# A change to a kernel

A Trainium2 kernel in raw Bass. Each change is traced through the code before it is run; then its result is given, and at the end why.

## The inputs

From the reference program:

~~~python
kernel_name = 'mk_vit_tower_cls_d4_tok_img768_r4_22caa5'
~~~

The reference program's inputs, by name, type and shape:

~~~text
x: float32 [64, 3, 84, 84]
cls_tok: float32 [1, 1, 192]
L0_tok_conv_w: float32 [192, 3, 16, 16]
L0_tok_conv_b: float32 [192]
L0_tok_pos_table: float32 [1024, 192]
L0_attn_qA: float32 [192, 48]
L0_attn_qB: float32 [48, 192]
L0_attn_kA: float32 [192, 48]
L0_attn_kB: float32 [48, 192]
L0_attn_vA: float32 [192, 48]
L0_attn_vB: float32 [48, 192]
L0_attn_o_w: float32 [192, 192]
L0_ffn_gate_w: float32 [192, 32]
L0_ffn_gate_b: float32 [32]
L0_ffn_w1: float32 [32, 192, 768]
L0_ffn_b1: float32 [32, 768]
L0_ffn_w2: float32 [32, 768, 192]
L0_ffn_b2: float32 [32, 192]
L1_attn_qkv_w: float32 [2304, 192]
L1_attn_proj_w: float32 [192, 768]
L1_attn_proj_b: float32 [192]
L1_attn_tab_kv: float32 [30, 64]
L1_attn_tab_kh: float32 [30, 64]
L1_attn_tab_vv: float32 [30, 64]
L1_attn_tab_vh: float32 [30, 64]
L1_ffn_Wg: float32 [192, 8]
L1_ffn_W1: float32 [8, 192, 768]
L1_ffn_b1: float32 [8, 768]
L1_ffn_W2: float32 [8, 768, 192]
L1_ffn_b2: float32 [8, 192]
L2_attn_qkv_w: float32 [576, 192]
L2_attn_proj_w: float32 [192, 192]
L2_attn_proj_b: float32 [192]
L2_attn_rand_matrix: float32 [12, 16, 32]
L2_ffn_ln1_g: float32 [192]
L2_ffn_ln1_b: float32 [192]
L2_ffn_in_w: float32 [576, 192]
L2_ffn_in_b: float32 [576]
L2_ffn_out_w: float32 [192, 192]
L2_ffn_out_b: float32 [192]
L2_ffn_mlp_w1: float32 [192, 768]
L2_ffn_mlp_b1: float32 [768]
L2_ffn_mlp_w2: float32 [768, 192]
L2_ffn_mlp_b2: float32 [192]
L2_ffn_ln2_g: float32 [192]
L2_ffn_ln2_b: float32 [192]
L2_ffn_gate_w: float32 [4, 192]
L2_ffn_gate_b: float32 [4]
L2_ffn_exp_w1: float32 [4, 192, 768]
L2_ffn_exp_b1: float32 [4, 768]
L2_ffn_exp_w2: float32 [4, 768, 192]
L2_ffn_exp_b2: float32 [4, 192]
L3_attn_Wq: float32 [192, 192]
L3_attn_bq: float32 [192]
L3_attn_Wk: float32 [192, 192]
L3_attn_bk: float32 [192]
L3_attn_Wv: float32 [192, 192]
L3_attn_bv: float32 [192]
L3_attn_Wo: float32 [192, 192]
L3_attn_bo: float32 [192]
L3_ffn_g1: float32 [192]
L3_ffn_b1: float32 [192]
L3_ffn_g2: float32 [192]
L3_ffn_b2: float32 [192]
L3_ffn_Wr: float32 [192]
L3_ffn_br: float32 []
L3_ffn_Wq: float32 [192, 192]
L3_ffn_bq: float32 [192]
L3_ffn_Wk: float32 [192, 192]
L3_ffn_bk: float32 [192]
L3_ffn_Wv: float32 [192, 192]
L3_ffn_bv: float32 [192]
L3_ffn_Wo: float32 [192, 192]
L3_ffn_bo: float32 [192]
L3_ffn_Wm: float32 [192, 192]
L3_ffn_bm: float32 [192]
L3_ffn_W1: float32 [192, 768]
L3_ffn_bf1: float32 [768]
L3_ffn_W2: float32 [768, 192]
L3_ffn_bf2: float32 [192]
~~~

## The kernel

This version passes the check below. Parts that the changes do not touch are left out, as marked.

~~~python
import numpy as np
import concourse.bass as bass
from concourse import mybir
from contextlib import ExitStack
F32 = mybir.dt.float32
F32R = mybir.dt.float32r
I32 = mybir.dt.int32
ALU = mybir.AluOpType
ACT = mybir.ActivationFunctionType
AX = mybir.AxisListType
D = 192
DA = 128
DB = D - DA
IMG, SLOT = 64, 26
SIDE = 5
TOK = IMG * SLOT
# ... lines 17 to 20 left out
BLOCKS = [(0, 3), (3, 3), (6, 3), (9, 4)]
# ... lines 22 to 31 left out
        self.sem, self.at = sem, at
class Attention:
    def __init__(self, dram, kind, H, d, G, qk, qcol, vcol, C, dve_steps, scale=1.0, bias=None, vb=None, ob=None,
                 no=2, R=96, NC=2, low_rank=False, mix=False):
        self.dram, self.kind, self.H, self.d, self.G = dram, kind, H, d, G
        self.qk, self.qcol, self.vcol, self.C, self.dve_steps = qk, qcol, vcol, C, dve_steps
        self.scale, self.bias, self.vb, self.ob, self.no = scale, bias, vb, ob, no
        self.no_q = 4 if kind in ("performer", "causal") else NC
        self.R, self.NC, self.HCH, self.low_rank, self.mix = R, NC, H // NC, low_rank, mix
# ... lines 41 to 64 left out
def vit_tower(nc, a, out, stop=99):
    ctx = ExitStack()
    def sb(name, shape, dt=F32, scope=None):
        return (scope or ctx).enter_context(nc.sbuf_tensor(name, shape, dt))
    def pb(name):
        return ctx.enter_context(nc.psum_tensor(name, [128, 512], F32))
    signals = {}
    def signal(name, start=START):
        signals[name] = Signal(ctx.enter_context(nc.semaphore(name)), start)
        return signals[name]
    with ctx:
        h_tok = sb("h_tok", [128, TILES, D])
        y_tok = sb("y_tok", [128, TILES, D])
        n_tok = sb("n_tok", [128, TILES, D])
# ... lines 79 to 97 left out
        AW, NARROW, MIXED_END = 5760, 2304, 3584
# ... lines 99 to 115 left out
        sb("cv_pad", [128, RAW_AT + AW + 3 * 256 + 5 * D - (PIX // 128) * (TOK + D) - TILES * D], scope=cv)
        conv_row = sb("conv_row", [1, TOK + D], scope=cv)
# ... lines 118 to 122 left out
        spare_low = sb("spare_low", [128, AW - NARROW], scope=nr)
        nr.close()
        at = ExitStack()
        wp_hi = sb("wp_hi", [128, AW], F32R, at)
        wp_lo = sb("wp_lo", [128, AW], F32R, at)
        xs = sb("xs", [128, 3, 2, 128], F32R, at)
# ... lines 129 to 134 left out
        q_t = sb("q_t", [128, 4 * 424], scope=at)
        k_t = sb("k_t", [128, 4, 416], scope=at)
        k_x = sb("k_x", [128, 12 * 416], scope=at)
        v_x = sb("v_x", [128, 2 * 768], scope=at)
        z_t = [sb(f"z_t{j}", [128, 12, SLOT], scope=at) for j in range(2)]
        p_t = [sb(f"p_t{j}", [128, 12, 32], scope=at) for j in range(2)]
        p_x = [sb(f"p_x{j}", [128, 12, 32], scope=at) for j in range(2)]
        o_f = sb("o_f", [128, 2 * 6 * 208], scope=at)
# ... lines 143 to 145 left out
        out_raw = o_f[:, 6 * 208:12 * 208][:, 0:6 * D]
# ... lines 147 to 151 left out
        x_f = sb("x_f", [128, 2, TOK], scope=dp)
# ... lines 153 to 169 left out
        pix_in = [ctx.enter_context(nc.semaphore(f"pix_in{c}")) for c in range(PIX // 128)]
        names = ["consts_in", "conv_in", "phase_done", "dve_step", "act_step", "pool_step",
                 "w_in0", "w_in1", "w_split", "h_full", "h_act", "h_split", "y_full", "y_used", "att_in",
                 "job_full", "job_used", "staged", "bd_zero", "bd_full", "bd_low", "qk_ready", "s_full", "s_used", "z_full", "p_full",
                 "px_full", "av_full", "av_used", "t_full", "t_used", "out_done", "bridge", "k_done",
                 "o_split", "it_dve", "holds", "root", "normed", "hi_full", "scale_full", "lo_full", "hi_step", "rel_table", "att_hi", "att_ready"]
        s = {n: signal(n) for n in names}
        route = {n: ctx.enter_context(nc.semaphore("route_" + n)) for n in
                 ("rows_clear", "tables", "counted", "ranked", "slots", "places", "rows_out", "x_turned", "x_kept", "up_full",
                  "hid_full", "h_turned", "h_kept", "y_full", "y_kept", "b_full", "b_used", "step")}
        mix = {n: ctx.enter_context(nc.semaphore("mix_" + n)) for n in
               ("early", "factors", "logits", "scores", "s_out", "s_in", "s_all", "ranked", "m_out", "m_all", "shares",
                "pooled", "raised", "added", "kept", "mixed", "step")}
        factors = {n: ctx.enter_context(nc.semaphore("factors_" + n)) for n in ("in", "out_in", "full", "moved")}
        wide_in = {n: ctx.enter_context(nc.semaphore("wide_" + n)) for n in
                   ("qkv", "out", "high", "low", "out_high", "out_ready")}
        tile = {n: ctx.enter_context(nc.semaphore("tile_" + n)) for n in ("updated", "stats", "mean")}
        made = {"updated": 0, "means": 0}
        v_clear = ctx.enter_context(nc.semaphore("v_clear"))
        clearings = [0]
        gate_w = ctx.enter_context(nc.semaphore("gate_w"))
        gates_so_far = [0]
        w_up_in = [ctx.enter_context(nc.semaphore(f"w_up_in{j}")) for j in range(4)]
        w_down_in = [ctx.enter_context(nc.semaphore(f"w_down_in{j}")) for j in range(4)]
        x_e_in = [ctx.enter_context(nc.semaphore(f"x_e_in{j}")) for j in range(PLACES // 4)]
        y_out = [ctx.enter_context(nc.semaphore(f"y_out{j}")) for j in range(4)]
        y_tok_in = [ctx.enter_context(nc.semaphore(f"y_tok_in{j}")) for j in range(4)]
        s["consts_in"].at = s["w_in0"].at = s["w_in1"].at = s["att_in"].at = s["out_done"].at = s["bridge"].at = 0
        s["phase_done"].at = s["conv_in"].at = 0
        phases = []
        def base(**adds):
            b = {k: signals[k].at for k in adds}
            for k, v in adds.items():
                signals[k].at += v
            return b
# ... lines 205 to 212 left out
        def beside(phase, *others):
            def in_turn(parts):
                def run_parts(eng):
                    for part in parts:
# ... lines 217 to 226 left out
        def conv_phase():
            b = base(job_full=TILES, job_used=TILES)
            before = claim("means")
            def tensor(pe):
# ... lines 231 to 243 left out
                def bias(t):
                    nc.tensor.matmul(bank[t % 8][:, 0:D], conv_row[0:1, 128 * t:128 * t + 128],
                                     conv_row[0:1, TOK:TOK + D], start=False, stop=True)\
# ... lines 247 to 260 left out
            def vector(dve):
# ... lines 262 to 264 left out
                for t in range(TILES):
# ... lines 266 to 268 left out
                    if t:
                        statistics(dve, h_tok, t - 1, s["job_used"].sem, b["job_used"] + t)
                    if t > 1:
                        mean_of(dve, t - 2, before)
                statistics(dve, h_tok, TILES - 1, s["job_used"].sem, b["job_used"] + TILES)
# ... lines 274 to 283 left out
        def norm_phase(src, dst, *others):
            b = base(dve_step=1, act_step=1, scale_full=1)
            means = made["means"]
            ON_DVE = 7
            def vector(dve):
                dve.wait_ge(s["act_step"].sem, b["act_step"] + 1)
                nc.vector.reciprocal(rstd[:, 2, :], rstd[:, 1, :]).then_inc(s["dve_step"].sem, 1)
                dve.wait_ge(s["dve_step"].sem, b["dve_step"] + 1)
                nc.vector.scalar_tensor_tensor(rstd[:, 3, :], mv[:, :, 0], -1.0, rstd[:, 2, :], ALU.mult,
                                               ALU.mult).then_inc(s["scale_full"].sem, 1)
                for t in range(ON_DVE):
                    nc.vector.tensor_scalar(dst[:, t, :], src[:, t, :], mv[:, t, 0:1], rstd[:, 2, t:t + 1],
                                            ALU.subtract, ALU.mult)
            def scalar(act):
                preload(ACT.Sqrt)
                act.wait_ge(tile["mean"], means)
                nc.scalar.activation(rstd[:, 1, :], mv[:, :, 1], ACT.Sqrt, bias=eps[:, 0:1]).then_inc(s["act_step"].sem, 1)
                act.wait_ge(s["scale_full"].sem, b["scale_full"] + 1)
                for t in range(ON_DVE, TILES):
                    nc.scalar.activation(dst[:, t, :], src[:, t, :], ACT.Identity, bias=rstd[:, 3, t:t + 1],
                                         scale=rstd[:, 2, t:t + 1])
            phases.append(beside(dict(vector=vector, scalar=scalar), *others))
# ... lines 306 to 325 left out
        def x_made(eng, at, cols):
            group = [128 * (t0 + n) >= cols for t0, n in TBLK].index(True)
            eng.wait_ge(s["lo_full"].sem, at + group + 1)
        def features_phase(src, *others, ln=None, norm_of=None, plain=False, keep=None, gate=None, clear=False, ahead_of="attention"):
# ... lines 330 to 461 left out
            def gpsimd(pool):
                if gate:
                    pool.wait_ge(gate_w, gate_at + 1)
                    nc.gpsimd.tensor_tensor(gw[:, :, g_n:2 * g_n], gate_raw, gw[:, :, 0:g_n].bitcast(F32),
                                            ALU.subtract).then_inc(gate_w, 1)
                if norm_of is not None:
                    pool.wait_ge(s["t_used"].sem, b["t_used"] + 1 + len(on_dve))
# ... lines 469 to 483 left out
        def five(o, wh, wl, xh, xl, xbt, w_first, start=True, stop=True):
            parts = [(wh[0], xh), (wh[0], xl), (wl[0], xh), (wh[1], xbt), (wl[1], xbt)]
# ... lines 486 to 489 left out
        def gates(E, g_col, gb_col, kind, plain=False):
            steps = {"softmax": 6, "top1": 10, "top2": 22}[kind]
            gates_in = gates_so_far[0]
            x_at = x_from["lo_full"]
# ... lines 494 to 499 left out
            G = gate[:, :, 0:E]
# ... lines 501 to 600 left out
        def expert_weights(E, dram, after, spread=False):
            b = base(w_split=4 * E, w_in0=16 * ((E + 1) // 2), w_in1=16 * (E // 2))
            def sync(sp):
                sp.wait_ge(s[after[0]].sem, after[1])
                for e in range(min(E, 2)):
                    sp.dma_start(raw[e][:, :], dram[e]).then_inc((s["w_in0"], s["w_in1"])[e].sem, 16)
            def gpsimd(pool):
                split_weights(pool, b, 0, 0, 0)
            r1 = raw[0][:, 0:2 * HID].rearrange("p (k n) -> p k n", k=2)
            r2 = raw[0][:, 2 * HID:RAW].rearrange("p (c n) -> p c n", c=HC)
            def high(act, part):
                act.wait_ge(s["w_in0"].sem, b["w_in0"] + 16)
                o, x = (w1_hi[0][:, :, :], r1) if part == 0 else (w2[0][:, :, 0:D], r2)
                nc.scalar.activation(o, x, ACT.Identity).then_inc(s["w_split"].sem, 1)
            def low(dve):
                dve.wait_ge(s["w_split"].sem, b["w_split"] + 2)
                nc.vector.tensor_tensor(w1_lo[0][:, :, :], r1, w1_hi[0][:, :, :].bitcast(F32), ALU.subtract)\
                    .then_inc(s["w_split"].sem, 1)
                nc.vector.tensor_tensor(w2[0][:, :, D:2 * D], r2, w2[0][:, :, 0:D].bitcast(F32), ALU.subtract)\
                    .then_inc(s["w_split"].sem, 1)
            if spread:
                return dict(sync=sync), dict(high=[lambda act: high(act, 0), lambda act: high(act, 1)], late=True), dict(b, low=low)
            return dict(sync=sync), dict(gpsimd=gpsimd), b
        def split_weights(pool, b, e, j, i, before_low=None):
# ... lines 625 to 629 left out
            nc.gpsimd.tensor_copy(w1_hi[j][:, :, :], r1).then_inc(s["w_split"].sem, 1)
            nc.gpsimd.tensor_copy(w2[j][:, :, 0:D], r2).then_inc(s["w_split"].sem, 1)
            if before_low:
                before_low()
            pool.wait_ge(s["w_split"].sem, b["w_split"] + 4 * e + 1)
            nc.gpsimd.tensor_tensor(w1_lo[j][:, :, :], r1, w1_hi[j][:, :, :].bitcast(F32),
                                    ALU.subtract).then_inc(s["w_split"].sem, 1)
            pool.wait_ge(s["w_split"].sem, b["w_split"] + 4 * e + 2)
            nc.gpsimd.tensor_tensor(w2[j][:, :, D:2 * D], r2, w2[j][:, :, 0:D].bitcast(F32),
                                    ALU.subtract).then_inc(s["w_split"].sem, 1)
        def experts_phase(E, dram, b1_col, b2_col, res, func, weights, gating=None, onto=None, stats_of=None):
            b = base(h_full=24 * E, h_act=24 * E, h_split=24 * E, y_full=TILES * (E + 1),
# ... lines 642 to 644 left out
            updated = claim("updated") if onto is not None else None
            before = claim("means") if stats_of is not None else None
            w_in = [s["w_in0"], s["w_in1"]]
            STEPS = 24 + TILES
            x_at = x_from["lo_full"]
# ... lines 650 to 662 left out
            def sync(sp):
                if E > 2:
                    with sp.Fori(0, E // 2 - 1) as i:
                        for j in range(2):
                            sp.wait_ge(s["w_split"].sem, b["w_split"] + 4 * (2 * i + j + 1))
                            sp.dma_start(raw[j][:, :], dram[bass.ds(2 * i + j + 2, 1)]
                                         .rearrange("o p n -> p (o n)")).then_inc(w_in[j].sem, 16)
            def gpsimd(pool):
                def next_weights(e, j, i):
                    pool.wait_ge(s["h_split"].sem, b["h_split"] + 24 * e + 12)
                    def before_low():
                        pool.wait_ge(s["h_split"].sem, b["h_split"] + 24 * e + 24)
                        hold(pool)
                    split_weights(pool, b, e + 1, j, i, before_low)
                if E > 1:
                    next_weights(0, 1, 0)
                    with pool.Fori(0, E // 2 - 1) as i:
                        for j in range(2):
                            next_weights(2 * i + 1 + j, j, i + 1)
            def tensor(pe):
                if gating:
                    gating["tensor"][0](pe)
                def second_biases():
                    if gating:
                        gating["tensor"][2](pe)
                    x_made(pe, x_at, TOK)
                    for t in range(TILES):
                        if t >= 4:
                            pe.wait_ge(s["y_used"].sem, b["y_used"] + t - 3)
                        if E == 1:
                            l, r = row[0:1, ROW_COLS["ones"]], row[0:1, ROW_COLS[b2_col]]
                        else:
                            l, r = gate_t[0:E, 128 * t:128 * t + 128], dat[0:E, DATA_COLS[b2_col]]
                        nc.tensor.matmul(bank[t % 4][:, 0:D], l, r, start=True, stop=True)\
                            .then_inc(s["y_full"].sem, 1)
                def up(e, j, k):
                    t0, nt = BLOCKS[k]
                    c = slice(128 * t0, 128 * (t0 + nt))
# ... lines 701 to 707 stand in the diff
                        five(o, [w1_hi[j][:, 0, mc], w1_hi[j][:, 1, mc]],
                             [w1_lo[j][:, 0, mc], w1_lo[j][:, 1, mc]],
                             xa_hi[:, c], xa_lo[:, c], xb[:, c], True).then_inc(s["h_full"].sem, 1)
                def down(e, j, k):
                    t0, nt = BLOCKS[k]
                    for t in range(nt):
                        n = TILES * (e + 1) + t0 + t
                        if t == 0:
# ... lines 716 to 725 left out
                def body(e, j, i):
                    pe.wait_ge(s["w_split"].sem, b["w_split"] + 4 * (e + 1) - (1 if is_first(e) else 0))
                    up(e, j, 0)
                    if is_first(e) and gating:
                        gating["tensor"][1](pe)
                    for k in range(1, 4):
                        up(e, j, k)
                        if is_first(e) and k == 1:
                            second_biases()
                            pe.wait_ge(s["w_split"].sem, b["w_split"] + 4)
# ... lines 736 to 738 left out
            def scalar(act):
                if gating:
                    gating["scalar"][0](act)
                preload(func)
                def body(e, j, i):
                    for k, (t0, nt) in enumerate(BLOCKS):
                        for m in range(HC):
# ... lines 746 to 751 left out
                            nc.scalar.activation(hid[(6 * k + m) % 3][:, 0:128 * nt],
                                                 bank[4 + (6 * k + m) % 4][:, 0:128 * nt], func,
                                                 bias=bias).then_inc(s["h_act"].sem, 1)
                        if gating and k == 0 and is_first(e):
                            gating["scalar"][1](act)
                over_experts(act, body)
            def vector(dve):
                if low_of_first is not None:
                    low_of_first(dve)
                if gating:
                    gating["vector"](dve)
                def add_second_biases():
                    for t in range(TILES):
                        dve.wait_ge(s["y_full"].sem, b["y_full"] + t + 1)
                        nc.vector.tensor_tensor(res[:, t, :], bank[t % 4][:, 0:D], res[:, t, :],
                                                ALU.add).then_inc(s["y_used"].sem, 1)
                def split(e, j, k):
                    t0, nt = BLOCKS[k]
                    w = 128 * nt
# ... lines 771 to 774 left out
                    for m in range(HC):
# ... lines 776 to 781 left out
                        nc.vector.tensor_tensor(hid_lo[k % 2][:, m, 0:w], h,
                                                hid_hi[k % 2][:, m, 0:w].bitcast(F32),
                                                ALU.subtract).then_inc(s["h_split"].sem, 1)
                def total(t):
                    done = s["y_used"].sem, b["y_used"] + TILES * E + t + 1
                    if onto is not None:
                        dve.wait_ge(*done)
                        nc.vector.tensor_tensor(onto[:, t, :], onto[:, t, :], res[:, t, :], ALU.add)\
                            .then_inc(tile["updated"], 1)
                        done = tile["updated"], updated + t + 1
                    if stats_of is not None:
                        statistics(dve, stats_of, t, *done)
                def gather(e, j, k):
                    last = isinstance(e, int) and e == E - 1
                    t0, nt = BLOCKS[k]
                    for t in range(t0, t0 + nt):
# ... lines 798 to 801 left out
                        nc.vector.scalar_tensor_tensor(res[:, t, :], o[:, 0:D], g, res[:, t, :], ALU.mult,
# ... lines 803 to 807 left out
                        nc.vector.scalar_tensor_tensor(res[:, t, :], o[:, D:2 * D], g, res[:, t, :], ALU.mult,
                                                       ALU.add).then_inc(s["y_used"].sem, 1)
                        if last and t and stats_of is not None:
                            mean_of(dve, t - 1, before)
                    if last and t == TILES - 1:
                        total(t)
                        if stats_of is not None:
                            mean_of(dve, t, before)
                def body(e, j, i):
                    split(e, j, 0)
                    for k in range(1, 4):
                        split(e, j, k)
                        if is_first(e) and k == 1:
                            add_second_biases()
                        gather(e, j, k - 1)
                    gather(e, j, 3)
                over_experts(dve, body, 1 if E > 2 else 0)
            phases.append(dict(tensor=tensor, scalar=scalar, vector=vector, gpsimd=gpsimd, sync=sync))
        def route_tables():
            def sync(sp):
# ... lines 828 to 834 stand in the diff
            upto = rp[:, 256:360].rearrange("p (e k) -> p e k", e=E)
            before = rp[:, 360:424].rearrange("p (e f) -> p e f", e=E)
            places = rp[0:1, 424:424 + E * N].rearrange("p (b e) -> p b e", e=E)
            chosen = gsc[:, 2, 0:TILES * E]
            c3 = chosen.rearrange("p (t e) -> p t e", e=E)
            inv = sml[:, 32:32 + TILES]
            rows_d, back_d = route_rows, route_back
            def sync(sp):
                sp.wait_ge(route["places"], 1)
                def of_expert(p):
                    e = sp.value_load(place[0:1, p:p + 1], min_val=0, max_val=E - 1)
                    return pack[bass.ds(e, 1)].rearrange("o p n -> p (o n)")
                def up_weights(p):
                    w, src = w_e[p % 4], of_expert(p)
                    sp.dma_start(w[:, 0:HID], src[:, 0:HID]).then_inc(w_up_in[p % 4], 16)
                    sp.dma_start(w[0:DB + 1, HID:2 * HID], src[0:DB + 1, HID:2 * HID]).then_inc(w_up_in[p % 4], 16)
                def down_weights(p):
                    w, src = w_e[p % 4], of_expert(p)
                    sp.dma_start(w[:, 2 * HID:RAW], src[:, 2 * HID:RAW]).then_inc(w_down_in[p % 4], 16)
                for p in range(3):
                    up_weights(p)
                    down_weights(p)
                sp.wait_ge(route["rows_out"], 16 * TILES)
                for q in range(N // 4):
                    sp.dma_start(x_in[:, 4 * q:4 * q + 4, :], rows_d[512 * q:512 * q + 512, :]
                                 .rearrange("(q p) n -> p q n", p=128)).then_inc(x_e_in[q], 16)
                    if q == 0:
                        up_weights(3)
                        down_weights(3)
                for p in range(4, N):
                    for ahead in range(p if p == 4 else p + 2, min(p + 3, N)):
                        sp.wait_ge(route["up_full"], 2 * (ahead - 4) + 2)
# ... lines 867 to 872 stand in the diff
                    sp.dma_start(y_tok[:, t0:t0 + nt, :], back_d[128 * t0:128 * (t0 + nt), :]
                                 .rearrange("(t p) d -> p t d", p=128)).then_inc(y_tok_in[q], 16)
            def gpsimd(pool):
                pool.wait_ge(route["rows_clear"], 16)
                pool.wait_ge(route["tables"], 32)
                pool.wait_ge(route["slots"], 1)
                for t in range(TILES):
                    nc.gpsimd.indirect_dma_start(rows_d[:, :], bass.IndirectOffsetOnAxis(slot[:, t:t + 1], 0),
                                                 x_ext[:, t, :], None).then_inc(route["rows_out"], 16)
                for p in range(N):
                    pool.wait_ge(route["y_kept"], p + 1)
                    pool.wait_ge(x_e_in[p // 4], 16)
                    nc.gpsimd.indirect_dma_start(
                        back_d[:, :], bass.IndirectOffsetOnAxis(x_in[:, p, D + 1:D + 2].bitcast(I32), 0),
                        y_e[p % 4][:, :], None).then_inc(y_out[p % 4], 16)
            def tensor(pe):
                gating["tensor"][0](pe)
# ... lines 890 to 897 left out
                gating["tensor"][1](pe)
                gating["tensor"][2](pe)
                for t in range(TILES):
                    if t >= 4:
                        pe.wait_ge(route["b_used"], t - 3)
                    nc.tensor.matmul(bank[4 + t % 4][:, 0:D], gate_t[0:E, 128 * t:128 * t + 128],
                                     dat[0:E, DATA_COLS[b2_col]], start=True, stop=True).then_inc(route["b_full"], 1)
# ... lines 905 to 1044 left out
        def quantise_phase(x):
# ... lines 1046 to 1072 left out
            phases.append(dict(tensor=tensor, vector=vector))
        mask_b = spare_low[:, 0:TOK]
        mask_row = wp_hi[0:1, MIXED_END:MIXED_END + TOK]
        bias_hi, bias_lo = (wp_hi[0:1, MIXED_END + TOK + D * j:MIXED_END + TOK + D * j + D] for j in range(2))
        KEEP = max(1, int(round(0.15 * SLOT)))
        turn_d = nc.dram_tensor("turn", (2, TOK), F32).ap()
        s_b = spare_low[:, TOK:2 * TOK]
        s_row = o_f[0:1, 0:TOK]
        shares = o_f[:, 4 * 416:6 * 416].rearrange("p (c n) -> p c n", c=2)
# ... lines 1082 to 1091 left out
        def on_all(k):
            line = turn_d[k:k + 1, :]
            return bass.AP(line.tensor, line.offset, [[0, 128], [1, TOK]])
        def attention_weights(cfg, after, parts=False, cleared=False):
            cols = 2 * cfg.C + (cfg.no + (2 if cfg.mix else 0)) * D
            low_rank = cfg.low_rank
            parts = parts or low_rank
            b = base(att_in=0 if low_rank else 16, att_hi=2 if parts else 1, att_ready=1, pool_step=1)
            n, QW = 4 * cfg.G * SLOT, 4 * cfg.G * SLOT + 8
            pads = [xs[:, p, :, :].rearrange("p j (m s) -> p (j m) s", s=32)[:, :, SLOT:32] for p in range(3)] + [p[:, :, SLOT:32] for p in p_t] + [v_x[:, :]]
            pads += [q_t[:, 0:cfg.no_q * QW].rearrange("p (c n) -> p c n", n=QW)[:, :, n:QW], rel_a[:, :, 20:32]]
            def sync(sp):
                if low_rank:
                    return
                sp.wait_ge(s["phase_done"].sem, 3 * after)
                sp.dma_start(wp_raw[:, 0:cols], a[cfg.dram]).then_inc(s["att_in"].sem, 16)
            def weights_in(eng):
# ... lines 1109 to 1111 left out
                else:
                    eng.wait_ge(s["att_in"].sem, b["att_in"] + 16)
            def high(act, p):
                weights_in(act)
                c = slice(cols // 2 * p, cols // 2 * (p + 1))
                nc.scalar.activation(wp_hi[:, c], wp_raw[:, c], ACT.Identity).then_inc(s["att_hi"].sem, 1)
            def scalar(act):
                if not parts:
                    weights_in(act)
                    nc.scalar.activation(wp_hi[:, 0:cols], wp_raw[:, 0:cols], ACT.Identity)\
                        .then_inc(s["att_hi"].sem, 1)
            def gpsimd(pool):
                for m in () if cleared else pads[:-3]:
                    nc.gpsimd.memset(m.bitcast(F32) if m.dtype == F32R else m, 0.0)
                if not cleared:
                    pool.wait_ge(s["att_hi"].sem, b["att_hi"] + (2 if parts else 1))
                    nc.gpsimd.tensor_tensor(wp_lo[:, 0:cols], wp_raw[:, 0:cols], wp_hi[:, 0:cols].bitcast(F32),
                                            ALU.subtract).then_inc(s["pool_step"].sem, 1)
                pool.wait_ge(s["pool_step"].sem, b["pool_step"] + 1)
                nc.gpsimd.memset(pads[-2], 0.0).then_inc(s["att_ready"].sem, 1)
                if not cleared:
                    nc.gpsimd.memset(pads[-3], 0.0).then_inc(v_clear, 1)
            if not cleared:
                clearings[0] += 1
            def low(dve):
                dve.wait_ge(s["att_hi"].sem, b["att_hi"] + 2)
                nc.vector.tensor_tensor(wp_lo[:, 0:cols], wp_raw[:, 0:cols], wp_hi[:, 0:cols].bitcast(F32),
                                        ALU.subtract).then_inc(s["pool_step"].sem, 1)
            if parts:
# ... lines 1141 to 1146 stand in the diff
            free = signals["w_split"].at
            def sync(sp):
                sp.wait_ge(s["w_split"].sem, free)
                sp.dma_start(wp_raw[:, 0:QKV], a[cfg.dram][:, 0:QKV]).then_inc(wide_in["qkv"], 16)
                sp.wait_ge(s["phase_done"].sem, 3 * after)
                sp.dma_start(out_raw, a[cfg.dram][:, QKV:QKV + OUT]).then_inc(wide_in["out"], 16)
            def high(act, p):
                act.wait_ge(wide_in["qkv"], 16)
                c = slice(QKV // 4 * p, QKV // 4 * (p + 1))
                nc.scalar.activation(wp_hi[:, c], wp_raw[:, c], ACT.Identity).then_inc(wide_in["high"], 1)
            def low(eng, tensor_tensor, p):
                eng.wait_ge(wide_in["high"], 2 * p + 2)
                c = slice(QKV // 2 * p, QKV // 2 * (p + 1))
                tensor_tensor(wp_lo[:, c], wp_raw[:, c], wp_hi[:, c].bitcast(F32), ALU.subtract)\
                    .then_inc(wide_in["low"], 1)
            def gpsimd(pool):
                for m in [xs[:, p, :, :].rearrange("p j (m s) -> p (j m) s", s=32)[:, :, SLOT:32] for p in range(3)] \
                        + [p[:, :, SLOT:32] for p in p_t] + [rel_a[:, :, 20:32]]:
                    nc.gpsimd.memset(m.bitcast(F32) if m.dtype == F32R else m, 0.0)
                low(pool, nc.gpsimd.tensor_tensor, 0)
                pool.wait_ge(wide_in["low"], 2)
                n = 4 * cfg.G * SLOT
                nc.gpsimd.memset(q_t[:, 0:cfg.no_q * (n + 8)].rearrange("p (c n) -> p c n", n=n + 8)[:, :, n:n + 8],
                                 0.0).then_inc(s["att_ready"].sem, 1)
                nc.gpsimd.memset(v_x[:, :], 0.0).then_inc(v_clear, 1)
            clearings[0] += 1
            return dict(sync=sync, gpsimd=gpsimd, high=[lambda act, p=p: high(act, p) for p in range(4)],
                        low=[lambda dve: low(dve, nc.vector.tensor_tensor, 1)])
        def output_weights(pool, cfg):
            c = slice(2 * cfg.C, 2 * cfg.C + cfg.no * D)
            pool.wait_ge(wide_in["out"], 16)
            nc.gpsimd.tensor_copy(wp_hi[:, c], out_raw).then_inc(wide_in["out_high"], 1)
            pool.wait_ge(wide_in["out_high"], 1)
            nc.gpsimd.tensor_tensor(wp_lo[:, c], out_raw, wp_hi[:, c].bitcast(F32), ALU.subtract)\
                .then_inc(wide_in["out_ready"], 1)
            pool.wait_ge(wide_in["out_ready"], 1)
        def attention(cfg, res, *others, stats_too=True):
            G, R, NC, HCH, H, d, no = cfg.G, cfg.R, cfg.NC, cfg.HCH, cfg.H, cfg.d, cfg.no
            NI, n = IMG // (4 * G), 4 * G * SLOT
            QW = n + 8
# ... lines 1187 to 1194 left out
            if G == 4:
# ... lines 1196 to 1208 left out
                dve_order = [("normalise", 1, 0), ("split", 0, -1), ("shift", 3, 0), ("normalise", 2, 0),
                             ("spread", 0, 1), ("normalise", 3, 0), ("shift", 0, 1), ("normalise", 0, 1),
# ... lines 1211 to 1233 left out
            if cfg.kind == "causal":
                parts = [[qk.index((x, c)), qk.index((x + "r", c))] for x in "kq" for c in range(NC)]
# ... lines 1236 to 1259 left out
            C = cfg.dve_steps
            x_at = x_from["lo_full"]
# ... lines 1262 to 1303 left out
            def sync(sp):
                sp.dma_start(early, a["earlier"].rearrange("m (t u) -> m t u", u=SLOT)).then_inc(mix["early"], 16)
                sp.wait_ge(mix["scores"], 4)
                sp.dma_start(turn_d[0:1, :], s_row).then_inc(mix["s_out"], 16)
                sp.wait_ge(mix["s_out"], 16)
                sp.dma_start(s26, scores_of(0)).then_inc(mix["s_in"], 16)
                sp.dma_start(s_b, on_all(0)).then_inc(mix["s_all"], 16)
                sp.wait_ge(mix["ranked"], 1)
                sp.dma_start(scores_of(1), m26).then_inc(mix["m_out"], 16)
                sp.wait_ge(mix["m_out"], 16)
                sp.dma_start(mask_b, on_all(1)).then_inc(mix["m_all"], 16)
# ... lines 1315 to 1318 left out
            def mixing(pool, i, step):
                ti = slice(n * i, n * i + n)
                m, h = 8, n // 2
                parts = [(c, slice(n * i + h * y, n * i + h * y + h), slice(h * y, h * y + h),
# ... lines 1323 to 1343 left out
                else:
# ... lines 1345 to 1347 left out
                    nc.gpsimd.tensor_scalar(shares[:, 0, :], mask_b[:, ti], -1.0, 1.0, ALU.mult, ALU.add)\
                        .then_inc(mix["kept"], 1)
                    pool.wait_ge(mix["kept"], i + 1)
# ... lines 1351 to 1354 left out
            def gpsimd(pool):
                if rel_kind:
                    nc.gpsimd.memset(rel_table, 0.0).then_inc(s["rel_table"].sem, 1)
                    pool.wait_ge(s["rel_table"].sem, b["rel_table"] + 1)
                    for k in range(4):
                        nc.gpsimd.tensor_copy(rel_table[32 * k:32 * k + 20, 64 * k:64 * k + 64],
                                              dat[32 * k:32 * k + 20, DATA_COLS["tabv"]])\
                            .then_inc(s["rel_table"].sem, 1)
                    pool.wait_ge(s["rel_table"].sem, b["rel_table"] + 5)
                def stage(t):
                    x_made(pool, x_at, 104 * t + 104)
                    if t > 1:
                        pool.wait_ge(s["job_full"].sem, b["job_full"] + at["v", t - 2, halves - 1] + 1)
                    for p, x in enumerate((xa_hi, xa_lo, xb)):
                        o = xs[:, p, t % 2, :].rearrange("p (m s) -> p m s", s=32)[:, :, 0:SLOT]
                        nc.gpsimd.tensor_copy(o, x[:, 104 * t:104 * t + 104].rearrange("p (m s) -> p m s", s=SLOT))\
                            .then_inc(s["staged"].sem, 1)
                def blocks(t):
                    pool.wait_ge(s["staged"].sem, b["staged"] + 3 * min(t + 2, 16))
                    pool.wait_ge(s["px_full"].sem, b["px_full"] + t + 1)
                    if t > 1:
                        pool.wait_ge(s["av_full"].sem, b["av_full"] + halves * (t - 1))
                    for im in (2, 3):
                        r = slice(32 * im, 32 * im + 32)
                        nc.gpsimd.tensor_copy(p_bd[t % 2][r, :, SLOT * im:SLOT * im + SLOT],
                                              p_x[t % 2][r, 0:H, 0:SLOT]).then_inc(s["bd_low"].sem, 1)
                        pool.wait_ge(s["bd_low"].sem, b["bd_low"] + 2 * t + im - 1)
                stage(0)
                stage(1)
                pool.wait_ge(s["bd_zero"].sem, b["bd_zero"] + 1)
                if rel_kind:
                    output_weights(pool, cfg)
                for t in range(16):
                    blocks(t)
                    if t < 14:
                        stage(t + 2)
                    if cfg.mix:
                        i, g = divmod(t, G)
                        if g == 0 and i:
                            mixing(pool, i - 1, "keep")
                        elif g:
                            mixing(pool, i, ("shares", "raise", "add")[g - 1])
                if cfg.mix:
                    mixing(pool, NI - 1, "keep")
            ready = s["att_ready"].at
            cleared_by = clearings[0]
            def tensor(pe):
                pe.wait_ge(s["att_ready"].sem, ready)
# ... lines 1403 to 1497 left out
                def value_projection(t):
                    pe.wait_ge(s["staged"].sem, b["staged"] + 3 * (t + 1))
                    for v in range(halves):
                        o = job("v", t, v)[:, 0:WH]
                        c0 = cfg.vcol + WH * v
                        five(o, w_pair(wp_hi, c0, WH), w_pair(wp_lo, c0, WH), xs[:, 0, t % 2, :], xs[:, 1, t % 2, :],
                             xs[:, 2, t % 2, :], False).then_inc(s["job_full"].sem, 1)
# ... lines 1505 to 1569 left out
            def scalar(act):
                act.wait_ge(s["att_ready"].sem, ready)
# ... lines 1572 to 1574 left out
                def projections(i, ys):
                    if cfg.kind == "causal" and i:
                        act.wait_ge(s["qk_ready"].sem, b["qk_ready"] + 4 * (i - 1) + parts.index(ys) + 1)
# ... lines 1578 to 1608 left out
                def value_projection(t):
                    j = t % 2
                    if t == 0:
                        act.wait_ge(v_clear, cleared_by)
# ... lines 1613 to 1701 left out
            def vector(dve):
# ... lines 1703 to 1739 left out
                dve.wait_ge(s["att_ready"].sem, ready)
# ... lines 1741 to 1747 left out
                def rope(i, part):
# ... lines 1749 to 1751 left out
                    dve.wait_ge(s["job_used"].sem, b["job_used"] + at["qk", i, parts[part][1]] + 1)
# ... lines 1753 to 1768 left out
                def spread(i):
# ... lines 1770 to 1782 left out
                def shift(t, g):
# ... lines 1784 to 1793 left out
                    if cfg.kind == "log2":
                        link(nc.vector.tensor_reduce(mx, sc, AX.X, ALU.max))
                        link(nc.vector.tensor_scalar(mx, mx, LOG2E, None, ALU.mult))
                        nc.vector.scalar_tensor_tensor(z, sc, LOG2E, bc(mx.unsqueeze(2), n3), ALU.mult,
                                                       ALU.subtract).then_inc(s["s_used"].sem, 1)
# ... lines 1799 to 1882 left out
                def split_result(i):
                    o_f = result(i)
                    if i:
                        dve.wait_ge(s["job_used"].sem, b["job_used"] + at["out", i - 1, 1] + 1)
                    dve.wait_ge(s["av_used"].sem, b["av_used"] + halves * G * (i + 1))
# ... lines 1888 to 1906 left out
                def all_statistics(tiles):
                    for y in tiles:
                        statistics(dve, res, y, s["t_used"].sem, b["t_used"] + y + 1)
                    for y in tiles:
                        mean_of(dve, y, before)
                def add_back(i, g):
                    for y in added_back(i, g):
                        dve.wait_ge(s["t_full"].sem, b["t_full"] + y + 1)
                        nc.vector.tensor_tensor(res[:, y, :], bank[back_banks[y % NB]][:, 0:D], res[:, y, :],
# ... lines 1916 to 1918 left out
                for name, i, g in turns(dve_order):
                    if name == "spread":
# ... lines 1921 to 1923 left out
                        spread(i)
# ... lines 1925 to 1929 left out
                    elif name == "shift":
                        shift(G * i + g, g)
                    elif name == "normalise":
                        if cfg.mix and i == 0 and g == 1:
                            ranks()
                        normalise(G * i + g, g)
                        if cfg.mix and g == 2:
                            pool_images(i)
                    elif name == "split":
# ... lines 1939 to 1943 left out
                assert done[0] == b["it_dve"] + C * NI, (cfg.dram, (done[0] - b["it_dve"]) / NI)
# ... lines 1945 to 1949 left out
            routed = dict(sync=sync) if cfg.mix else {}
            phases.append(beside(dict(tensor=tensor, scalar=scalar, vector=vector, gpsimd=gpsimd, **routed), *others))
        qk4 = [("q", 0), ("q", 1), ("k", 0), ("k", 1)]
        std = dict(H=12, d=16, G=4, qk=qk4, qcol=lambda x: 96 * x, vcol=2 * D, C=3 * D)
        l0 = Attention("L0_att", "causal", 6, 32, 4, [(k, c) for k in ("q", "qr", "k", "kr") for c in range(2)],
                    lambda x: 96 * x, 4 * D, 5 * D, 25, scale=32 ** -0.5, low_rank=True)
        l1 = Attention("L1_att", "rel", 12, 64, 2, [(k, c) for k in ("q", "k") for c in range(6)],
                    lambda x: 128 * x, 12 * 128, 18 * 128, 65, scale=0.125, ob="L1_ob", no=6, R=128, NC=6)
        l2a = Attention("L2_att", "performer", dve_steps=17, ob="L2a_ob", NC=4, **std)
        l2f = Attention("L2_fat", "softmax", dve_steps=17, scale=0.25, bias="L2f", vb="L2f_vb", ob="L2f_ob", **std)
        l3a = Attention("L3_att", "log2", dve_steps=25, bias="L3a", vb="L3a_vb", ob="L3a_ob", **std)
        l3f = Attention("L3_fat", "softmax", dve_steps=19, scale=0.25, bias="L3f", vb="L3f_vb", ob="L3f_ob", mix=True,
                     **std)
        def scores_done():
            return "s_full", signals["s_full"].at + 16
        route_rows = nc.dram_tensor("route_rows", (128 * PLACES, ROW), F32).ap()
        route_back = nc.dram_tensor("route_back", (TOK + 128 * PLACES, D), F32).ap()
        conv_phase()
        features_phase(n_tok, attention_weights(l0, 1), norm_of=h_tok, clear=True)
        load, split, w = expert_weights(32, a["L0_exp"], scores_done())
        attention(l0, h_tok, load)
        features_phase(n_tok, split, norm_of=h_tok, gate=("L0_g", 32), ahead_of="experts")
        g = gates(32, "L0_g", "L0_gb", "softmax")
        experts_phase(32, a["L0_exp"], "L0_b1", "L0_b2", h_tok, ACT.Gelu, w, g, stats_of=h_tok)
        features_phase(n_tok, relative_weights(l1, len(phases)), norm_of=h_tok, clear=True)
# ... lines 1975 to 2001 stand in the diff
        experts_phase(1, a["L3_mlp"], "L3_b1", "L3_b2", y_tok, ACT.Gelu, w, onto=h_tok)
        block = ctx.enter_context(nc.Block())
        loads = [(shp[:, :], a["shape_pack"]), (dat[:, :], a["data_pack"]), (row[:, :], a["row_pack"]),
                 (tok0[:, :, :], a["tok0"])]
        CONSTS = len(loads)
        started = [n for n in names if signals[n] and n not in
                   ("consts_in", "conv_in", "w_in0", "w_in1", "att_in", "out_done", "bridge", "phase_done", "holds")]
        def run(eng, kind):
            for n, ph in enumerate(phases):
                if kind in ph:
                    ph[kind](eng)
                if kind != "gpsimd":
                    eng.drain().then_inc(s["phase_done"].sem, 1)
                if not ph.get("runs_on"):
                    eng.wait_ge(s["phase_done"].sem, 3 * (n + 1))
        @block.sync
        def _(sp):
# ... lines 2019 to 2027 left out
            for ph in phases:
                if "sync" in ph:
                    ph["sync"](sp)
            for t0, nt in BLOCKS:
                sp.wait_ge(tile["updated"], out_from + t0 + nt)
                sp.dma_start(out[:, t0:t0 + nt, :], h_tok[:, t0:t0 + nt, :]).then_inc(s["out_done"].sem, 16)
            sp.wait_ge(s["out_done"].sem, 16 * len(BLOCKS))
            sp.wait_ge(s["phase_done"].sem, 3 * len(phases))
# ... lines 2036 to 2236 left out
~~~

## The check

Each version is built for the chip and then run in the instruction-level simulator with its race detector on. The run must end, and the outputs must be finite and agree with the reference within bounds. A version can fail by a data race, a semaphore race, a deadlock, NaN or inf, wrong values, a read of memory that it has not written, or a refusal by the build. The simulator fills memory that was never written with NaN and refuses most reads of bytes that still belong to an earlier tile.

## Change 1, to the kernel above

~~~diff
--- before.py
+++ after.py
@@ -701,7 +701,7 @@
                     for m in range(HC):
                         n = 24 * e + 6 * k + m
                         if is_first(e):
-                            x_made(pe, x_at, TOK if k == 0 and m > 1 else 128 * (t0 + nt))
+                            x_made(pe, x_at, 1280 if k == 0 and m > 1 else 128 * (t0 + nt))
                         pe.wait_ge(s["h_act"].sem, b["h_act"] + n - 3)
                         o = bank[4 + (6 * k + m) % 4][:, 0:128 * nt]
                         mc = slice(128 * m, 128 * m + 128)
@@ -828,7 +828,7 @@
                 sp.dma_start(rp[:, :], a["route_tables"]).then_inc(route["tables"], 16)
                 sp.dma_start(x_ext[:, :, D:ROW], a["numbers"]).then_inc(route["tables"], 16)
             return dict(sync=sync)
-        def routed_phase(pack, b2_col, res, gating):
+        def routed_phase(pack, b2_col, res, gating, next_load):
             E, N = 8, PLACES
             updated, means_before = claim("updated"), claim("means")
             tri, ones, = rp[:, 0:128], rp[:, 128:256]
@@ -867,6 +867,7 @@
                         up_weights(ahead)
                     sp.wait_ge(route["y_full"], p - 3)
                     down_weights(p)
+                next_load["sync"](sp)
                 for j in range(4):
                     sp.wait_ge(y_out[j], 16 * (N // 4))
                 for q, (t0, nt) in enumerate(BLOCKS):
@@ -1141,6 +1142,33 @@
                 return dict(sync=sync, high=[lambda act: high(act, 0), lambda act: high(act, 1)], gpsimd=gpsimd,
                             low=[low] if cleared else [], late=not low_rank)
             return dict(sync=sync, scalar=scalar, gpsimd=gpsimd)
+        def early_weights(cfg, raw_home, after, cleared):
+            cols = 2 * cfg.C + (cfg.no + (2 if cfg.mix else 0)) * D
+            b = base(att_in=16, att_ready=1, pool_step=2)
+            n, QW = 4 * cfg.G * SLOT, 4 * cfg.G * SLOT + 8
+            x = raw_home[:, 0:cols]
+            before_ready = [q_t[:, 0:cfg.no_q * QW].rearrange("p (c n) -> p c n", n=QW)[:, :, n:QW]]
+            if not cleared:
+                before_ready += [xs[:, p, :, :].rearrange("p j (m s) -> p (j m) s", s=32)[:, :, SLOT:32].bitcast(F32)
+                                 for p in range(3)] + [p[:, :, SLOT:32] for p in p_t]
+                clearings[0] += 1
+            def sync(sp):
+                if after is not None:
+                    sp.wait_ge(s["phase_done"].sem, 3 * after)
+                sp.dma_start(x, a[cfg.dram]).then_inc(s["att_in"].sem, 16)
+            def gpsimd(pool):
+                pool.wait_ge(s["att_in"].sem, b["att_in"] + 16)
+                nc.gpsimd.tensor_copy(wp_hi[:, 0:cols], x).then_inc(s["pool_step"].sem, 1)
+                pool.wait_ge(s["pool_step"].sem, b["pool_step"] + 1)
+                nc.gpsimd.tensor_tensor(wp_lo[:, 0:cols], x, wp_hi[:, 0:cols].bitcast(F32), ALU.subtract)\
+                    .then_inc(s["pool_step"].sem, 1)
+                for m in before_ready[1:]:
+                    nc.gpsimd.memset(m, 0.0)
+                pool.wait_ge(s["pool_step"].sem, b["pool_step"] + 2)
+                nc.gpsimd.memset(before_ready[0], 0.0).then_inc(s["att_ready"].sem, 1)
+                if not cleared:
+                    nc.gpsimd.memset(v_x[:, :], 0.0).then_inc(v_clear, 1)
+            return dict(sync=sync), dict(gpsimd=gpsimd)
         def relative_weights(cfg, after):
             QKV, OUT = 2 * cfg.C, cfg.no * D
             b = base(att_ready=1)
@@ -1975,27 +2003,29 @@
         attention(l1, h_tok)
         features_phase(x_ext[:, :, 0:D], dict(sync=lambda sp, n=len(phases): sp.wait_ge(s["phase_done"].sem, 3 * n)), route_tables(), norm_of=h_tok, plain=True)
         g = gates(8, "L1_g", None, "top1", plain=True)
-        routed_phase(a["L1_exp"], "L1_b2", h_tok, g)
-        features_phase(n_tok, attention_weights(l2a, len(phases), parts=True), norm_of=h_tok, clear=True)
+        load, split = early_weights(l2a, o_f[:, 0:2 * 6 * 208], None, cleared=False)
+        routed_phase(a["L1_exp"], "L1_b2", h_tok, g, load)
+        load, split_next = early_weights(l2f, spare_low, len(phases), cleared=True)
+        features_phase(n_tok, split, load, norm_of=h_tok, clear=True)
         attention(l2a, h_tok)
-        kept = features_phase(n_tok, attention_weights(l2f, len(phases), parts=True, cleared=True), ln="ln_L2f1", norm_of=h_tok, keep=y_tok,
-                              clear=True)
+        kept = features_phase(n_tok, split_next, ln="ln_L2f1", norm_of=h_tok, keep=y_tok, clear=True)
         load, split, w = expert_weights(1, a["L2_mlp"], scores_done())
         attention(l2f, y_tok, load, kept, stats_too=False)
         features_phase(y_tok, split, ahead_of="experts")
         experts_phase(1, a["L2_mlp"], "L2m_b1", "L2m_b2", y_tok, ACT.Gelu, w, stats_of=y_tok)
         mlp_divided = signals["w_split"].at
-        load, split, w = expert_weights(4, a["L2_exp"], ("w_split", mlp_divided), spread=True)
+        load, split, w = expert_weights(4, a["L2_exp"], ("w_split", mlp_divided))
         features_phase(n_tok, load, split, ln="ln_L2f2", norm_of=y_tok, gate=("L2_g", 4), ahead_of="experts")
         g = gates(4, "L2_g", "L2_gb", "top2")
         experts_phase(4, a["L2_exp"], "L2e_b1", "L2e_b2", y_tok, ACT.Gelu, w, g, onto=h_tok, stats_of=h_tok)
-        norm_phase(h_tok, n_tok, attention_weights(l3a, len(phases)))
+        own = attention_weights(l3a, len(phases))
+        load, split_next = early_weights(l3f, spare_low, len(phases), cleared=True)
+        norm_phase(h_tok, n_tok, own, load)
         quantise_phase(n_tok)
         features_phase(n_tok, clear=True)
         attention(l3a, h_tok)
-        kept = features_phase(n_tok, attention_weights(l3f, len(phases), parts=True, cleared=True), ln="ln_L3f1", norm_of=h_tok, keep=y_tok,
-                              clear=True)
-        load, split, w = expert_weights(1, a["L3_mlp"], scores_done(), spread=True)
+        kept = features_phase(n_tok, split_next, ln="ln_L3f1", norm_of=h_tok, keep=y_tok, clear=True)
+        load, split, w = expert_weights(1, a["L3_mlp"], scores_done())
         attention(l3f, y_tok, load, kept)
         features_phase(n_tok, split, ln="ln_L3f2", norm_of=y_tok, ahead_of="experts")
         out_from = made["updated"]
~~~

### Trace

1. Diff, in order.
 - `up` in `experts_phase`: the PE wait for k == 0, m > 1 drops from `TOK` = 1664 columns to 1280. It touches `lo_full`, `xa_hi`/`xa_lo`/`xb` and banks 4 to 7.
 - `routed_phase` gains `next_load`, and its sync stream calls it before the `y_out` waits.
 - New `early_weights`: a DMA into `raw_home` that increments `att_in` by 16, Pool work on `wp_hi` and `wp_lo`, memsets of the `q_t`, `xs`, `p_t` and `v_x` pads, and `pool_step`, `att_ready`, `v_clear`.
 - L2: l2a's raw weights go to `o_f`, l2f's to `spare_low`. Both count on `att_in`.
 - L2_exp and L3_mlp lose `spread=True`.
 - L3: l3f's raw load joins `norm_phase` beside l3a's own load. Its split stays in the later features phase.

2. Does any up matmul read columns too early? `BLOCKS` gives k = 0 columns 0:384, k = 1 384:768, k = 2 768:1152, k = 3 1152:1664. For k = 0, m = 0 and 1 wait for 384, and later m wait for 1280, which covers block 0. For k = 1 and 2 the waits are 768 and 1152. For k = 3 the wait is `128 * 13` = 1664. `second_biases` calls `x_made(pe, x_at, TOK)` as well. Each operand read is covered by its own wait. Whether the old 1664 also protected banks 6 and 7, used from m = 2, from a features transpose depends on `TBLK` and the features body, which are left out. That stays open.

3. Shapes. `std` has C = 576 and l2a, l2f and l3a have no = 2, so cols = 1152 + 384 = 1536. l3f has mix, so cols = 1152 + 4*192 = 1920. `o_f[:, 0:2496]` holds 1536. `spare_low` is 5760 - 2304 = 3456 wide and holds 1536 or 1920. `wp_hi` is 5760 wide. All fit.

4. Is the Pool arithmetic legal and ordered? `tensor_copy(wp_hi[:, 0:cols], x)` and the subtraction have SBUF operands only, as in `split_weights`. The copy increments `pool_step` to b+1, Pool waits b+1, subtracts, increments to b+2, then waits b+2 before the memset that increments `att_ready`. The explicit wait supplies what the Trainium skill's GPSIMD page requires between dependent Pool instructions in the cross-core case. `base` adds pool_step=2, att_ready=1 and att_in=16, which matches the increments.

5. Pads. `attention_weights` with cleared false memsets `pads[:-3]`, which is `xs` and `p_t`, then `pads[-2]` (`q_t`) and `pads[-3]` (`v_x`). The new function clears the same set. With `cleared=True` only the `q_t` pad is cleared in both. `clearings[0]` rises once for l2a, and one `v_clear` increment goes with it. These agree.

6. Memory lifetime of the raw homes. `spare_low` serves `mask_b` and `s_b` only in mix, written after `sp.wait_ge(mix["scores"], 4)` and later, inside the l3f attention. The l3f split reads it in the earlier features phase, before Pool raises the `att_ready` that PE and ACT wait for at the start of that attention. l2f's load is held by `phase_done` until `routed_phase` ends. l2a's load into `o_f` has no phase wait of its own, but the sync stream has already passed `rows_out` and the `up_full`/`y_full` waits of the routed loop, which follow attention l1. Whether `x_in`, `w_e` or `y_e` overlays `o_f` depends on allocation lines that are left out.

7. Expert weights without spread. L2_exp then issues 4 `w_split` increments from Pool for expert 0: two copies, two subtractions. The first PE wait is 4*(0+1) - 1 = 3, the second is `b["w_split"] + 4`. Counts agree. L3_mlp takes the path L2_mlp uses, with E = 1. The sync part is the same in either form. `norm_of` and gate work share Pool, and nothing in the printed lines makes Pool's split wait for PE's use of that split. This closes on the printed counts.

8. Now `att_in` in L3, with X its value there. `own = attention_weights(l3a, len(phases))` takes X and adds 16. `early_weights(l3f, ...)` then takes X+16 and adds 16. Both sync functions enter the one `beside(...)` of `norm_phase`. l3a's is `sp.wait_ge(s["phase_done"].sem, 3 * after)`, then `dma_start(wp_raw...)` with +16. l3f's has the same wait at the same value, already satisfied, then `dma_start(x, a[cfg.dram])` with +16 on the same semaphore. Nothing printed between them waits on `att_in`.

9. Who consumes the first 16? l3a's `weights_in` waits `s["att_in"].sem >= b["att_in"] + 16` = X+16, after which ScalarE reads `wp_raw`. With both DMAs in flight, X+16 can be made of, say, 12 engine completions of the first and 4 of the second. Does the shared SP queue order them? The Trainium skill's page on DMA bandwidth and descriptors says completion is not FIFO per issuing engine, and that a wait can pass before DMA k has landed when DMA k+1's early completions fill the count. It asks for one semaphore per in-flight slot. So two different increments can meet this wait.

10. Could the left-out lines of `beside` insert a completion wait between the parts? Its visible lines are `for part in parts` inside `run_parts`. The printed parts contain none, and l3f's function holds only the phase wait, which l3a's load does not influence: `phase_done` is incremented by engine drains. Only the end of `norm_phase` could hold a consumer of l3a's load, and l3f's DMA starts before that.

11. The same question in L2. l2a's DMA (Y to Y+16) is issued late in `routed_phase`. Its only wait is Pool's `att_in >= Y+16` in the following features phase. l2f's DMA is issued in that features phase after `phase_done` reaches 3*n, which counts no step that waits on `att_in`. SP passes `y_out` waits between them, but those belong to other DMAs. So the l2f increments are not ordered after the Y+16 wait itself. In timing l2a's load will usually have landed. This one comes earlier in the program.

12. How does the unchanged code treat concurrent loads? `w_up_in[j]`, `x_e_in[j]`, `pix_in[c]`, `wide_in["qkv"]` and `wide_in["out"]` give separately consumed DMAs separate semaphores, and `route["tables"]` is awaited only at its full 32. Previously each `att_in` load was consumed within a phase before the next was issued. The change removes that separation twice, and no existing pattern closes step 9.

13. Weighing. Values, shapes, pads and split counts hold. The bank question of step 2 and the overlay question of step 6 rest on unseen lines. The shared `att_in` stands on printed lines, plainly at l3a's wait against l3f's load issued directly behind. The likely report is a wait on `att_in` that either DMA's increments can meet. The remaining doubt is whether the detector takes same-queue DMA increments as ordered.

Verdict before the run: it fails with a semaphore race (chance of passing: 24 in 100).

### Result

The version deadlocked.

~~~text
DeadlockException: Deadlock detected!
simulate(): machine quiescent with 7 timeline(s) still parked — deadlock:
  Core 0: DVE waits for PL, PL waits for DVE.
  The program has branches, so an instruction said to be still to come may never run.
  Core 0: DVE is stuck at I-10198 (EventSemaphore, just before kernel.py:1803): att_ready (Sem151) is 67 and must be >= 68. PL I-1819 (Memset, kernel.py:1168) would add 1, but comes 108 instructions after I-1634, where PL is stuck; 2 more instructions would add to it.
  Core 0: PL is stuck at I-1634 (TensorCopy, kernel.py:1407): px_full (Sem132) is 96 and must be >= 97. DVE I-10228 (StreamTranspose, kernel.py:1908) would add 1, but comes 20 instructions after I-10198, where DVE is stuck; 63 more instructions would add to it.
  Core 0: ACT is stuck at I-4326 (EventSemaphore, just before kernel.py:1612): att_ready (Sem151) is 67 and must be >= 68. PL I-1819 (Memset, kernel.py:1168) would add 1, but comes 108 instructions after I-1634, where PL is stuck; 2 more instructions would add to it.
  Core 0: PE is stuck at I-19468 (EventSemaphore, just before kernel.py:488): att_ready (Sem151) is 67 and must be >= 68. PL I-1819 (Memset, kernel.py:1168) would add 1, but comes 108 instructions after I-1634, where PL is stuck; 2 more instructions would add to it.
  Core 0: SP is stuck at I-863 (DMACopy, kernel.py:606): s_full (Sem128) is 96 and must be >= 128. PE I-19540 (Matmult, kernel.py:1451) would add 1, but comes 59 instructions after I-19468, where PE is stuck; 63 more instructions would add to it.
~~~

## Why change 1 failed

Another version passed the same check. Against the failing version (the hunks that bear on the fault; 2 others are left out):

~~~diff
--- before.py
+++ after.py
@@ -1142,9 +1143,16 @@
                 return dict(sync=sync, high=[lambda act: high(act, 0), lambda act: high(act, 1)], gpsimd=gpsimd,
                             low=[low] if cleared else [], late=not low_rank)
             return dict(sync=sync, scalar=scalar, gpsimd=gpsimd)
-        def early_weights(cfg, raw_home, after, cleared):
+        def early_load(cfg, raw_home, after):
             cols = 2 * cfg.C + (cfg.no + (2 if cfg.mix else 0)) * D
-            b = base(att_in=16, att_ready=1, pool_step=2)
+            def sync(sp):
+                if after is not None:
+                    sp.wait_ge(s["phase_done"].sem, 3 * after)
+                sp.dma_start(raw_home[:, 0:cols], a[cfg.dram]).then_inc(early_in[cfg.dram], 16)
+            return dict(sync=sync)
+        def early_split(cfg, raw_home, cleared):
+            cols = 2 * cfg.C + (cfg.no + (2 if cfg.mix else 0)) * D
+            b = base(att_ready=1, pool_step=2)
             n, QW = 4 * cfg.G * SLOT, 4 * cfg.G * SLOT + 8
             x = raw_home[:, 0:cols]
             before_ready = [q_t[:, 0:cfg.no_q * QW].rearrange("p (c n) -> p c n", n=QW)[:, :, n:QW]]
@@ -1168,7 +1172,7 @@
                 nc.gpsimd.memset(before_ready[0], 0.0).then_inc(s["att_ready"].sem, 1)
                 if not cleared:
                     nc.gpsimd.memset(v_x[:, :], 0.0).then_inc(v_clear, 1)
-            return dict(sync=sync), dict(gpsimd=gpsimd)
+            return dict(gpsimd=gpsimd)
         def relative_weights(cfg, after):
             QKV, OUT = 2 * cfg.C, cfg.no * D
             b = base(att_ready=1)
@@ -2003,12 +2007,11 @@
         attention(l1, h_tok)
         features_phase(x_ext[:, :, 0:D], dict(sync=lambda sp, n=len(phases): sp.wait_ge(s["phase_done"].sem, 3 * n)), route_tables(), norm_of=h_tok, plain=True)
         g = gates(8, "L1_g", None, "top1", plain=True)
-        load, split = early_weights(l2a, o_f[:, 0:2 * 6 * 208], None, cleared=False)
-        routed_phase(a["L1_exp"], "L1_b2", h_tok, g, load)
-        load, split_next = early_weights(l2f, spare_low, len(phases), cleared=True)
-        features_phase(n_tok, split, load, norm_of=h_tok, clear=True)
+        routed_phase(a["L1_exp"], "L1_b2", h_tok, g, early_load(l2a, o_f, None))
+        load = early_load(l2f, spare_low, len(phases))
+        features_phase(n_tok, early_split(l2a, o_f, cleared=False), load, norm_of=h_tok, clear=True)
         attention(l2a, h_tok)
-        kept = features_phase(n_tok, split_next, ln="ln_L2f1", norm_of=h_tok, keep=y_tok, clear=True)
+        kept = features_phase(n_tok, early_split(l2f, spare_low, cleared=True), ln="ln_L2f1", norm_of=h_tok, keep=y_tok, clear=True)
         load, split, w = expert_weights(1, a["L2_mlp"], scores_done())
         attention(l2f, y_tok, load, kept, stats_too=False)
         features_phase(y_tok, split, ahead_of="experts")
@@ -2019,12 +2022,12 @@
         g = gates(4, "L2_g", "L2_gb", "top2")
         experts_phase(4, a["L2_exp"], "L2e_b1", "L2e_b2", y_tok, ACT.Gelu, w, g, onto=h_tok, stats_of=h_tok)
         own = attention_weights(l3a, len(phases))
-        load, split_next = early_weights(l3f, spare_low, len(phases), cleared=True)
+        load = early_load(l3f, spare_low, len(phases))
         norm_phase(h_tok, n_tok, own, load)
         quantise_phase(n_tok)
         features_phase(n_tok, clear=True)
         attention(l3a, h_tok)
-        kept = features_phase(n_tok, split_next, ln="ln_L3f1", norm_of=h_tok, keep=y_tok, clear=True)
+        kept = features_phase(n_tok, early_split(l3f, spare_low, cleared=True), ln="ln_L3f1", norm_of=h_tok, keep=y_tok, clear=True)
         load, split, w = expert_weights(1, a["L3_mlp"], scores_done())
         attention(l3f, y_tok, load, kept)
         features_phase(n_tok, split, ln="ln_L3f2", norm_of=y_tok, ahead_of="experts")
~~~

`base()` advances a signal's planned count when a phase is built. `early_weights(l2f, ...)` is built before `attention(l2a, h_tok)`, so its `att_ready=1` is already counted when that attention takes `ready = s["att_ready"].at`. But l2f's Pool part, `split_next`, runs only in the features phase after that attention.

So DVE, ACT and PE wait for 68 while the semaphore stands at 67. The missing increment is the `nc.gpsimd.memset(before_ready[0], 0.0)` at I-1819. Pool reaches it only after `blocks(t)` of the l2a attention, and at t = 0 it waits for `px_full` 97, which DVE must supply past its own wait. SP's wait on `s_full` is downstream.

The repair splits the function. `early_load` claims nothing, and `early_split(l2f, ...)` is called after `attention(l2a, h_tok)`, so `ready` excludes it. The l3f call moves the same way; it would have closed the same cycle around `attention(l3a, h_tok)` (not run). This is a cure. The deciding rule comes from the code, and the message confirms it. A chip would hang too: the hangs page names unsatisfiable semaphore waits as a cause, and this threshold is unreachable on any schedule.

The trace in hindsight. Step 4 stopped short. Its sentence "`base` adds pool_step=2, att_ready=1 and att_in=16, which matches the increments" is true of the amounts, but it did not ask whether a threshold is read from the planned count between a claim and its increment. The printed `ready = s["att_ready"].at`, read when `attention` is built, and the calls `load, split_next = early_weights(l2f, ...)`, `attention(l2a, h_tok)`, then `features_phase(n_tok, split_next, ...)` show that one is. No step visited `ready`.

Steps 8 to 12 raised a second fault, the shared `att_in`. For L3, two loads sharing one semaphore are a hazard by the DMA page, but the run stopped before that phase (not run). For L2 the run got past l2a's wait, and the message names no race. The passing version lacks this fault: `early_in` gives l2a, l2f and l3f their own semaphores, leaving `att_in` to l3a's load. Step 13 ranked this possible fault first and did not see a deadlock certain on every schedule, so the verdict of a semaphore race named the wrong failure.

To carry over. When a change builds a phase's part earlier than the phase that runs it, check each count claimed at build time, such as `base(...)`, against every `.at` snapshot taken between the claim and the increment's place in the run order.
